# A change to a kernel

A Trainium2 kernel in raw Bass. Each change is traced through the code before it is run; then its result is given, and at the end why.

## The inputs

From the reference program:

~~~python
kernel_name = 'mk_flamingo_gated_d2_seqx_r4_d2bd43'
~~~

The reference program's inputs, by name, type and shape:

~~~text
x: float32 [128, 128, 256]
ctx_1024: float32 [128, 128, 256]
mask_BxSxS2_ik1: int32 [128, 128, 128]
g_xattn: float32 [2]
g_ffn: float32 [2]
L0_ffn_kernel: bfloat16 [256, 256]
L0_ffn_input_scale: float32 [1]
L0_ffn_kernel_scale: float32 [1]
L0_ffn_bias: bfloat16 [256]
L1_xattn_Wq: float32 [256, 256]
L1_xattn_bq: float32 [256]
L1_xattn_Wk: float32 [256, 256]
L1_xattn_bk: float32 [256]
L1_xattn_Wv: float32 [256, 256]
L1_xattn_bv: float32 [256]
L1_xattn_Wo: float32 [256, 256]
L1_xattn_bo: float32 [256]
L1_ffn_weight: float32 [256, 256]
L1_ffn_gamma: float32 [256]
L1_ffn_beta: float32 [256]
~~~

## The kernel

This version passes the check below. Parts that the changes do not touch are left out, as marked.

~~~python
from contextlib import ExitStack
import concourse.bass as bass
from concourse import mybir
FP32 = mybir.dt.float32
BF16 = mybir.dt.bfloat16
I32 = mybir.dt.int32
U32 = mybir.dt.uint32
ALU = mybir.AluOpType
ACT = mybir.ActivationFunctionType
AX = mybir.AxisListType
P = 128
D = 256
H = 16
DH = D // H
G = 4
HG = H // G
DC = D // P
BLK = P // DH
SHIFT_ROW = 7 * DH
VW = DH + 1
RING = 4
UNROLL = 2 * RING
EPS = 1e-5
SCALE = float(DH) ** -0.5
MASKED = -float(2 ** 32)
ROUND = 1.5 * 2.0 ** 23
# ... lines 27 to 32 stand in the diff
def build(nc, x, ctx, mask, g_xattn, g_ffn, f8_kernel, in_scale, kernel_scale, f8_bias,
          wq, bq, wk, bk, wv, bv, wo, bo, w_tern, gamma, beta, out):
    NB = x.shape[0]
    x_d = x.rearrange("b s d -> s b d")
    ctx_d = ctx.rearrange("b s d -> s b d")
# ... lines 38 to 42 left out
    with stack:
        def sb(name, shape, dt):
            return stack.enter_context(nc.sbuf_tensor(name, shape, dt))
        def ps(name, shape, dt):
            return stack.enter_context(nc.psum_tensor(name, shape, dt))
        def sem(name):
            return stack.enter_context(nc.semaphore(name))
        X = sb("X", [P, NB * D], FP32)
        identf = sb("identf", [P, P], FP32)
        ident = sb("ident", [P, P], BF16)
        gate = sb("gate", [P, 4], FP32)
        scales = sb("scales", [P, 4], FP32)
        inv_sk = sb("inv_sk", [P, 1], FP32)
        f8_bias_bc = sb("f8_bias_bc", [P, D], BF16)
        f8_w = sb("f8_w", [P, DC, D], BF16)
# ... lines 58 to 66 left out
        eps_col = sb("eps_col", [P, 2], FP32)
        zeros = sb("zeros", [P, D], BF16)
        stat4 = sb("stat4", [P, NB, 2], FP32)
        rstd4 = sb("rstd4", [P, NB], FP32)
        absmax = sb("absmax", [P, NB], FP32)
        QK = [sb(f"QK{n}", [P, G, 2, HG * DH], FP32) for n in range(RING)]
        parts = [sb(f"parts{n}", [P, G * 2 * HG, BLK, DH], BF16) for n in range(2)]
        stk = [sb(f"stk{n}", [P, 2, H, P], BF16) for n in range(2)]
# ... lines 75 to 80 stand in the diff
        stat = [sb(f"stat{n}", [P, 2], FP32) for n in range(RING)]
        rstd = [sb(f"rstd{n}", [P, 2], FP32) for n in range(RING)]
        stat_f = [sb(f"stat_f{n}", [P, 2], FP32) for n in range(2)]
        rstd_f = [sb(f"rstd_f{n}", [P, 2], FP32) for n in range(2)]
        nmax = sb("nmax", [P, H], FP32)
        shift = sb("shift", [P, 2 * H], BF16)
        shift_T = sb("shift_T", [2 * H, P], BF16)
# ... lines 88 to 120 stand in the diff
        consts_in = sem("consts_in")
        weights_in = sem("weights_in")
        ident_made = sem("ident_made")
# ... lines 124 to 127 left out
        tern_tot = sem("tern_tot")
        tern_made = sem("tern_made")
        setup_done = sem("setup_done")
# ... lines 131 to 137 stand in the diff
        rstd_made = sem("rstd_made")
        xn_made = sem("xn_made")
        high_made = sem("high_made")
        rest_made = sem("rest_made")
        mid_made = sem("mid_made")
        low_made = sem("low_made")
        v_made = sem("v_made")
        parts_made = sem("parts_made")
        stack_T = sem("stack_T")
        stack_out = sem("stack_out")
        max_scores = sem("max_scores")
        max_read = sem("max_read")
        shift_made = sem("shift_made")
        shift_Td = sem("shift_Td")
        shift_out = sem("shift_out")
        shift_in = sem("shift_in")
        scores = sem("scores")
        probs_made = sem("probs_made")
        attn_made = sem("attn_made")
        attn_out = sem("attn_out")
        attn_back = sem("attn_back")
        attn_read = sem("attn_read")
# ... lines 160 to 166 stand in the diff
        fq_T = sem("fq_T")
        fq_out = sem("fq_out")
        fy_made = sem("fy_made")
        slot_used = sem("slot_used")
        ctx_used = sem("ctx_used")
        mask_used = sem("mask_used")
        in_Td = sem("in_Td")
        in_out = sem("in_out")
# ... lines 175 to 198 left out
        def part(n, b, which=None):
# ... lines 200 to 206 left out
        def steps(run, lo, hi, first, last, engine, close=lambda: None):
            def outside(i):
                run(i, i % RING, lambda off: 0 <= i + off < NB)
                close()
            for i in range(lo, first):
                outside(i)
            with engine.Fori(first, last - UNROLL + 1, UNROLL) as i:
                for k in range(UNROLL):
                    run(i + k, (first + k) % RING, lambda off: True)
# ... lines 216 to 227 stand in the diff
            return t[:, b:b + 1] if isinstance(b, int) else t[:, bass.ds(b, 1)]
        @block.sync
        def _(sp):
            for tile, src in ((gate[:, 0:2], rows(g_xattn)), (gate[:, 2:4], rows(g_ffn)),
                              (scales[:, 0:1], rows(in_scale)), (scales[:, 1:2], rows(kernel_scale)),
# ... lines 233 to 236 left out
                              (gamma_bc[:, :], rows(gamma)), (beta_bc[:, :], rows(beta))):
                sp.dma_start(tile, src).then_inc(consts_in, 16)
            for n, w in enumerate((wq, wk, wv, wo, w_tern)):
# ... lines 240 to 265 stand in the diff
                if live(4):
                    if live(2):
                        sp.wait_ge(ctx_used, 1)
                        sp.sem_inc(ctx_used, -1)
                    s = k % 2
                    sp.dma_start(ctx_t[s], at(ctx_d, i + 4)).then_inc(ctx_in[s], 16)
                    if live(2):
                        sp.wait_ge(mask_used, 1)
                        sp.sem_inc(mask_used, -1)
                    sp.dma_start(mask_t[k % 2], at(mask_d, i + 4)).then_inc(mask_in[k % 2], 16)
# ... lines 276 to 292 left out
        def _(pool):
            own = [0]
            def mine(ins):
                own[0] += 1
                ins.then_inc(pool_own, 1)
            def settle():
                pool.wait_ge(pool_own, own[0])
            def hand_back():
                mine(pool.drain())
                pool.wait_ge(pool_own, own[0])
                pool.sem_inc(pool_own, -own[0])
                own[0] = 0
            mine(nc.gpsimd.memset(ident[:, :], 0.0))
            mine(nc.gpsimd.memset(identf[:, :], 0.0))
            settle()
            for m in (ident, identf):
                nc.gpsimd.affine_select(out=m[:, :], in_=m[:, :], compare_op=ALU.not_equal, fill=1.0, base=0,
                                        pattern=[[-1, P]], channel_multiplier=1).then_inc(ident_made, 1)
# ... lines 311 to 316 stand in the diff
            def inverse_root(dst, tmp, var):
                mine(nc.gpsimd.tensor_tensor(tmp, var, eps_col[:, 0:1], ALU.add))
                settle()
                return nc.gpsimd.tensor_tensor(dst, tmp, eps_col[:, 1:2], ALU.pow)
            def split_parts(k2, k4):
                pool.wait_ge(high_made, 1)
                pool.sem_inc(high_made, -1)
                nc.gpsimd.tensor_tensor(rest[:, :].rearrange("p (h d) -> p h d", d=DH),
                                        QK[k4][:, :, :, :].rearrange("p g w (h d) -> p (g w h) d", d=DH),
                                        part(k2, 0), ALU.subtract).then_inc(rest_made, 1)
            def split_low(k2):
                pool.wait_ge(mid_made, 1)
                pool.sem_inc(mid_made, -1)
# ... lines 330 to 374 stand in the diff
                if live(-3):
                    pool.wait_ge(fstats_made, 1)
                    pool.sem_inc(fstats_made, -1)
                    s = (k + 1) % 2
                    inverse_root(rstd_f[s][:, 0:1], rstd_f[s][:, 1:2], stat_f[s][:, 1:2]).then_inc(frstd_made, 1)
                if live(3):
                    pool.wait_ge(stats_made, 1)
                    pool.sem_inc(stats_made, -1)
                    s = (k + 3) % RING
                    inverse_root(rstd[s][:, 0:1], rstd[s][:, 1:2], stat[s][:, 1:2]).then_inc(rstd_made, 1)
# ... lines 385 to 409 left out
        def _(act):
# ... lines 411 to 419 left out
            def copy_stack(k2, g, bank=None):
                act.wait_ge(stack_T, g + 1)
                bank = g % 2 if bank is None else bank
                nc.scalar.activation(stk[k2][:, :, g * HG:(g + 1) * HG, :].rearrange("p w h t -> p w (h t)"),
                                     bank_tb[bank].rearrange("p (w n) -> p w n", w=2), ACT.Copy).then_inc(stack_out, 1)
            def exp_group(g):
                act.wait_ge(scores, g + 1)
                nc.scalar.activation(probs[g % 2][:, :, :], bank_exp[g % 2][:, :, :], ACT.Exp,
                                     scale=SCALE).then_inc(probs_made, 1)
            def copy_shift():
                act.wait_ge(shift_Td, 1)
                act.sem_inc(shift_Td, -1)
                nc.scalar.activation(shift_T[:, :], bank_xb[0][0:2 * H, 0:P], ACT.Copy).then_inc(shift_out, 1)
            def copy_attn():
                act.wait_ge(attn_made, 1)
                act.sem_inc(attn_made, -1)
                nc.scalar.activation(attn_T[:, :, :].rearrange("p g t -> p (g t)"), bank_o[:, :], ACT.Copy)\
                  .then_inc(attn_out, 1)
            def high(k2, k4):
                nc.scalar.activation(part(k2, 0), QK[k4][:, :, :, :].rearrange("p g w (h d) -> p (g w h) d", d=DH),
                                     ACT.Copy).then_inc(high_made, 1)
            def mid(k2):
                act.wait_ge(rest_made, 1)
# ... lines 443 to 487 stand in the diff
                if live(2):
                    act.wait_ge(in_Td, 1)
                    act.sem_inc(in_Td, -1)
                    nc.scalar.activation(in_T[:, :, :].rearrange("p c t -> p (c t)"), bank_t[1][:, :], ACT.Copy)\
                      .then_inc(in_out, 1)
# ... lines 493 to 543 left out
        def _(vec):
            own = [0]
            def mine(ins):
                own[0] += 1
                ins.then_inc(vec_own, 1)
                return own[0]
            def settle(n=None):
                vec.wait_ge(vec_own, own[0] if n is None else n)
            def hand_back():
                mine(vec.drain())
                vec.wait_ge(vec_own, own[0])
                vec.sem_inc(vec_own, -own[0])
                own[0] = 0
# ... lines 557 to 573 stand in the diff
                mine(v.tensor_scalar(e, e, F8_LEAST, F8_ROUND, ALU.max, ALU.mult))
                settle()
                mine(v.tensor_tensor(t, t, e, ALU.add))
                settle()
                return v.tensor_tensor(dst, t, e, ALU.subtract)
            for c in range(DC):
                mine(v.tensor_scalar(ff_t[:, :], f8_w[:, c, :], inv_sk[:, :], None, ALU.mult))
                settle()
                mine(round_f8(attn[:, :], ff_t[:, :], ff_e[:, :]))
                settle()
                mine(v.scalar_tensor_tensor(ff_e[:, :], attn[:, :], -1.0, attn[:, :], ALU.mult, ALU.max))
                settle()
# ... lines 586 to 591 stand in the diff
            vec.wait_ge(weights_in, 16 * 5)
            wt = X[:, (NB - 2) * D:NB * D]
            absw = rest[:, :]
            mine(v.scalar_tensor_tensor(absw, wt, -1.0, wt, ALU.mult, ALU.max))
            settle()
            v.reduce_sum(nmax[:, 0:1], absw, AX.X).then_inc(tern_sum, 1)
# ... lines 598 to 623 left out
            def normed(dst, b, mean, rs):
                return v.tensor_scalar(dst, xs(b), mean, rs, ALU.subtract, ALU.mult)
# ... lines 626 to 637 left out
            def max_group(g):
                vec.wait_ge(max_scores, g + 1)
                last = v.tensor_reduce(nmax[:, g * HG:(g + 1) * HG], bank_max[g % 2][:, :, :], axis=AX.X,
                                       op=ALU.max, negate=True)
                if g < G - 2:
                    last.then_inc(max_read, 1)
                else:
                    mine(last)
            def shift_high():
                vec.sem_inc(max_scores, -G)
                settle()
                return mine(v.tensor_copy(shift[:, 0:H], nmax[:, :]))
            def shift_low(n_hi):
                settle(n_hi)
                v.tensor_tensor(shift[:, H:2 * H], nmax[:, :], shift[:, 0:H], ALU.subtract).then_inc(shift_made, 1)
            bank_oh = bank_o[:, :].rearrange("p (h c) -> p h c", h=H)
            def attn_normed():
# ... lines 655 to 761 stand in the diff
                view = lambda t: t.rearrange("p (g n) -> p g n", g=G)
                if live(2):
                    n_bias = mine(v.tensor_scalar(ff_e[:, :], bqk_bc[:, 0, :], mask_s[s2][:, 2:3], None, ALU.mult))
# ... lines 765 to 892 left out
        def _(pe):
# ... lines 894 to 947 left out
            def stack_group(k2, g, bank, copied, signal=stack_T):
                if copied:
                    pe.wait_ge(stack_out, copied)
                for w in range(2):
                    for j in range(HG):
                        n = w * HG + j
                        last = nc.tensor.transpose(
# ... lines 955 to 957 left out
            def shift_transpose():
                pe.wait_ge(shift_made, 1)
                pe.sem_inc(shift_made, -1)
                pe.wait_ge(max_read, G - 2)
                pe.sem_inc(max_read, -(G - 2))
                nc.tensor.transpose(bank_xb[0][0:2 * H, 0:P], shift[:, :], ident[:, :]).then_inc(shift_Td, 1)
            def attn_transpose():
                pe.wait_ge(attn_out, 1)
                pe.sem_inc(attn_out, -1)
# ... lines 967 to 1033 stand in the diff
                here, nxt, last4 = k % 2, (k + 1) % 2, (k + 3) % RING
                if live(0):
                    pe.wait_ge(last_out, 1)
                    pe.sem_inc(last_out, -1)
                if live(2):
                    s = k % 2
                    pe.wait_ge(xn_made, 1)
                    pe.sem_inc(xn_made, -1)
                    pe.wait_ge(ctx_in[s], 16)
                    pe.sem_inc(ctx_in[s], -16)
                    for n in range(2 * DC):
                        src = (xn, ctx_t[s])[n // DC]
# ... lines 1046 to 1164 left out
~~~

## The check

Each version is built for the chip and then run in the instruction-level simulator with its race detector on. The run must end, and the outputs must be finite and agree with the reference within bounds. A version can fail by a data race, a semaphore race, a deadlock, NaN or inf, wrong values, a read of memory that it has not written, or a refusal by the build. The simulator fills memory that was never written with NaN and refuses most reads of bytes that still belong to an earlier tile.

## Change 1, to the kernel above

~~~diff
--- before.py
+++ after.py
@@ -27,6 +27,8 @@
 F8_ROUND = 1.5 * 2.0 ** 20
 F8_LEAST = 2.0 ** -6
 F8_MOST = 448.0
+F8_UP = 9.0 / 8.0 * 2.0 ** 119
+F8_DOWN = 2.0 ** -115
 EXPONENT = 0x7F800000
 QMAX = 127.0
 THRESHOLD = 0.7
@@ -75,6 +77,19 @@
         rest = sb("rest", [P, 2 * D], FP32)
         V = [sb(f"V{n}", [P, H, VW], FP32) for n in range(RING)]
         probs = [sb(f"probs{n}", [P, HG, P], FP32) for n in range(2)]
+        U = [t[:, :, :, :].rearrange("p g w n -> p (g w n)").rearrange("p (c t) -> p c t", c=4) for t in QK]
+        UM = [parts[n // 2][:, n % 2 * 16:n % 2 * 16 + 16, :, :].rearrange("p a b d -> p (a b d)").bitcast(FP32)
+              .rearrange("p (c e t) -> p c e t", c=4, e=2) for n in range(RING)]
+        a_probs = [stk[0][:, n, :, :].rearrange("p h t -> p (h t)").bitcast(FP32)
+                   .rearrange("p (h t) -> p h t", h=H // 2) for n in range(2)]
+        spare = stk[1][:, :, :, :].rearrange("p w h t -> p (w h t)").bitcast(FP32)
+        a_t, a_e = spare[:, 0:2 * D], spare[:, 2 * D:4 * D]
+        a_ctx = [spare[:, (4 + n) * D:(5 + n) * D] for n in range(RING)]
+        a_xn = [rest[:, n * D:(n + 1) * D] for n in range(2)]
+        probs_b = [t[:, :, :].rearrange("p h t -> p (h t)").bitcast(BF16) for t in probs]
+        sh = probs_b[0][:, 0:4 * P]
+        ones_b = probs_b[0][:, 4 * P:5 * P]
+        sh_T = probs_b[1][:, 0:4 * P]
         attn_T = sb("attn_T", [P, G, P], FP32)
         st6 = sb("st6", [P, 6], FP32)
         st6f = sb("st6f", [P, 6], FP32)
@@ -88,33 +103,40 @@
         rden = sb("rden", [P, H], FP32)
         attn = sb("attn", [P, D], FP32)
         ff_xy = sb("ff_xy", [P, 2, D], BF16)
-        ff_x, ff_y = ff_xy[:, 0, :], ff_xy[:, 1, :]
         ff_t = sb("ff_t", [P, D], FP32)
         ff_e = sb("ff_e", [P, D], FP32)
-        ff_q = [sb(f"ff_q{n}", [P, D], BF16) for n in range(2)]
-        ff_qT = sb("ff_qT", [P, DC, P], BF16)
-        ff_top = sb("ff_top", [P, 1], FP32)
-        ff_ok = sb("ff_ok", [P, 2], FP32)
-        ff_out = sb("ff_out", [P, 1], FP32)
+        a_y = ff_t[:, :].bitcast(BF16).rearrange("p (b n) -> p b n", b=2)
+        ff_qq = sb("ff_qq", [P, 2, D], BF16)
+        ff_q = [ff_qq[:, n, :] for n in range(2)]
+        ff_qT2 = sb("ff_qT2", [P, 2 * DC, P], BF16)
+        ff_qT = ff_qT2[:, 0:DC, :]
+        heads_eo = sb("heads_eo", [P, 2], FP32)
+        a_stat = sb("a_stat", [P, 2, 4, 2], FP32)
+        a_rstd = sb("a_rstd", [P, 2, 4], FP32)
+        a_shift = sb("a_shift", [P, 2, 4], FP32)
+        a_var = sb("a_var", [P, 4], FP32)
+        zero_col = sb("zero_col", [P, 1], FP32)
         xn = ff_xy[:, :, :].rearrange("p c n -> p (c n)").bitcast(FP32)
         ctx_t = [QK[2][:, :, :, :].rearrange("p g w n -> p (g w n)")[:, n * D:(n + 1) * D] for n in range(2)]
         in_T = QK[3][:, :, :, :].rearrange("p g w n -> p g (w n)")
         attn_nT = in_T[:, 0:DC, :]
         c_x = [t[:, :, :, :].rearrange("p g w n -> p (g w n)")[:, 0:D] for t in QK]
         c_q = [t[:, :, :, :].rearrange("p g w n -> p (g w n)")[:, D:2 * D] for t in QK]
-        mask_t = [ff_q[n][:, :].bitcast(I32) for n in range(2)]
+        mask_t = [ff_q[n].bitcast(I32) for n in range(2)]
         mask_z = zeros[:, 0:P]
         mask_b = [f8_w[:, n // 2, n % 2 * P:(n % 2 + 1) * P] for n in range(RING)]
         mask_T = [f8_bias_bc[:, n * P:(n + 1) * P] for n in range(2)]
         mask_s = [sb(f"mask_s{n}", [P, 3], FP32) for n in range(RING)]
-        bank_max = [ps(f"bank_max{n}", [P, HG, P], FP32) for n in range(2)]
-        bank_exp = [ps(f"bank_exp{n}", [P, HG, P], FP32) for n in range(2)]
+        max_pair = ps("bank_max", [P, 2, HG, P], FP32)
+        exp_pair = ps("bank_exp", [P, 2, HG, P], FP32)
+        bank_max = [max_pair[:, n, :, :] for n in range(2)]
+        bank_exp = [exp_pair[:, n, :, :] for n in range(2)]
         bank_t = [ps(f"bank_t{n}", [P, 512], FP32) for n in range(2)]
         bank_o = ps("bank_o", [P, 512], FP32)
         bank_m = ps("bank_m", [P, 512], FP32)
         bank_tb = [b[:, :].bitcast(BF16) for b in bank_t]
         bank_mb = bank_m[:, :].bitcast(BF16)
-        bank_xb = [b[:, :, :].rearrange("p h t -> p (h t)").bitcast(BF16) for b in bank_max]
+        bank_xb = [b.rearrange("p h t -> p (h t)").bitcast(BF16) for b in bank_max]
         scratch = stk[0][:, :, :, :].rearrange("p w h t -> p (w h t)").bitcast(FP32)
         ones = stk[1][:, :, :, :].rearrange("p w h t -> p (w h t)").bitcast(FP32)[:, 0:P]
         block = stack.enter_context(nc.Block())
@@ -131,7 +153,7 @@
         pass_ends = [sem(f"pass_end{n}") for n in range(3)]
         pool_own = sem("pool_own")
         vec_own = sem("vec_own")
-        x_in = [sem(f"x_in{n}") for n in range(RING)]
+        x_in = [sem(f"x_in{n}") for n in range(UNROLL)]
         ctx_in = [sem(f"ctx_in{n}") for n in range(RING)]
         mask_in = [sem(f"mask_in{n}") for n in range(2)]
         stats_made = sem("stats_made")
@@ -160,7 +182,10 @@
         fstats_made = sem("fstats_made")
         frstd_made = sem("frstd_made")
         grid_made = sem("grid_made")
-        fq_round = sem("fq_round")
+        norm_made = sem("norm_made")
+        fx_made = sem("fx_made")
+        m_made = sem("m_made")
+        y_out = sem("y_out")
         attn_x = sem("attn_x")
         x_added = sem("x_added")
         fq_made = sem("fq_made")
@@ -216,12 +241,28 @@
                 close()
             for i in range(last, hi):
                 outside(i)
-        A_LO, A_HI, A_FIRST, A_LAST = -4, NB + 4, 3, 3 + (NB - 8) // UNROLL * UNROLL
+        def steps_a(run, engine, close=lambda: None):
+            def outside(i):
+                run(i, i % UNROLL, lambda off: 0 <= i + off < NB)
+                close()
+            for i in range(A_LO, A_FIRST):
+                outside(i)
+            with engine.Fori(A_FIRST, A_LAST - UNROLL + 1, UNROLL) as i:
+                for k in range(UNROLL):
+                    run(i + k, (A_FIRST + k) % UNROLL, lambda off: True)
+                close()
+            for i in range(A_LAST, A_HI):
+                outside(i)
+        A_LO, A_HI, A_FIRST, A_LAST = -6, NB + 5, 6, 6 + (NB - 12) // UNROLL * UNROLL
         B_LO, B_HI, B_FIRST, B_LAST = -4, NB + 4, 4, 4 + (NB - 8) // UNROLL * UNROLL
         def xs(b):
             if isinstance(b, int):
                 return X[:, b * D:(b + 1) * D]
             return X[:, bass.ds(b * D, D)]
+        def xs2(b):
+            if isinstance(b, int):
+                return X[:, b * D:(b + 2) * D]
+            return X[:, bass.ds(b * D, 2 * D)]
         def at(t, b):
             return t[:, b, :] if isinstance(b, int) else t[:, bass.ds(b, 1), :].rearrange("p o n -> p (o n)")
         def col(t, b, w=1):
@@ -240,26 +281,22 @@
                 sp.dma_start(X[:, (NB - 10 + 2 * n) * D:(NB - 8 + 2 * n) * D].rearrange("p (c n) -> p c n", c=DC),
                              w.rearrange("(c p) n -> p c n", p=P)).then_inc(weights_in, 16)
             def step_a(i, k, live):
-                if live(4):
-                    if live(0):
+                if live(3):
+                    if live(-1):
                         sp.wait_ge(slot_used, 1)
                         sp.sem_inc(slot_used, -1)
-                    s = k % RING
-                    sp.dma_start(xs(i + 4), at(x_d, i + 4)).then_inc(x_in[s], 16)
-                    sp.dma_start(QK[s][:, :, 1, :], at(ctx_d, i + 4).rearrange("p (g n) -> p g n", g=G))\
-                      .then_inc(ctx_in[s], 16)
-                if live(0):
-                    sp.wait_ge(shift_out, 1)
-                    sp.sem_inc(shift_out, -1)
-                    sp.dma_start(stk[k % 2][SHIFT_ROW:SHIFT_ROW + 2, 0, :, :], shift_T[:, :]).then_inc(shift_in, 16)
+                    s = (k + 3) % RING
+                    sp.dma_start(a_ctx[s], at(ctx_d, i + 3)).then_inc(ctx_in[s], 16)
+                if live(6):
+                    sp.dma_start(xs(i + 6), at(x_d, i + 6)).then_inc(x_in[(k + 6) % UNROLL], 16)
             for i in range(A_LO, A_FIRST):
-                step_a(i, i % RING, lambda off, i=i: 0 <= i + off < NB)
+                step_a(i, i % UNROLL, lambda off, i=i: 0 <= i + off < NB)
             sp.wait_ge(tern_made, 1)
             with sp.Fori(A_FIRST, A_LAST - UNROLL + 1, UNROLL) as i:
                 for k in range(UNROLL):
-                    step_a(i + k, (A_FIRST + k) % RING, lambda off: True)
+                    step_a(i + k, (A_FIRST + k) % UNROLL, lambda off: True)
             for i in range(A_LAST, A_HI):
-                step_a(i, i % RING, lambda off, i=i: 0 <= i + off < NB)
+                step_a(i, i % UNROLL, lambda off, i=i: 0 <= i + off < NB)
             sp.drain().then_inc(pass_ends[0], 1)
             sp.wait_ge(pass_ends[0], 5)
             def step_b(i, k, live):
@@ -311,6 +348,10 @@
             mine(nc.gpsimd.memset(eps_col[:, 0:1], EPS))
             mine(nc.gpsimd.memset(eps_col[:, 1:2], -0.5))
             mine(nc.gpsimd.memset(zeros[:, :], 0.0))
+            mine(nc.gpsimd.memset(zero_col[:, :], 0.0))
+            mine(nc.gpsimd.memset(sh, 0.0))
+            mine(nc.gpsimd.memset(ones_b, 1.0))
+            mine(nc.gpsimd.memset(a_stat[:, :, :, :], 1.0))
             for v in V:
                 mine(nc.gpsimd.memset(v[:, :, :], 1.0))
             settle()
@@ -330,45 +371,51 @@
                 nc.gpsimd.tensor_tensor(part(k2, 2), rest[:, :].rearrange("p (h d) -> p h d", d=DH),
                                         part(k2, 1), ALU.subtract).then_inc(low_made, 1)
             def step_a(i, k, live):
-                if live(2):
-                    split_parts(k % 2, (k + 2) % RING)
-                if live(-3):
+                odd = k % 2 == 1
+                if odd and live(-5):
                     pool.wait_ge(grid_made, 1)
                     pool.sem_inc(grid_made, -1)
-                    mine(nc.gpsimd.tensor_tensor(ff_t[:, :], ff_t[:, :], ff_e[:, :], ALU.add))
+                    mine(nc.gpsimd.tensor_tensor(a_t, a_t, a_e, ALU.add))
                     settle()
-                    mine(nc.gpsimd.tensor_tensor(ff_q[(k + 1) % 2][:, :], ff_t[:, :], ff_e[:, :], ALU.subtract))
-                    settle()
-                    pool.sem_inc(fq_made, 1)
-                    pool.sem_inc(fq_round, 1)
+                    nc.gpsimd.tensor_tensor(ff_qq[:, :, :].rearrange("p b n -> p (b n)"), a_t, a_e, ALU.subtract)\
+                      .then_inc(fq_made, 1)
+                if live(1):
+                    s = (k + 1) % RING
+                    pool.wait_ge(in_out, 1)
+                    pool.sem_inc(in_out, -1)
+                    mine(nc.gpsimd.tensor_scalar(UM[s][:, :, 0, :], U[s], heads_eo[:, 0:1], 0.0, ALU.mult, ALU.add))
+                    nc.gpsimd.tensor_scalar(UM[s][:, :, 1, :], U[s], heads_eo[:, 1:2], 0.0, ALU.mult, ALU.add)\
+                      .then_inc(m_made, 1)
+                    v_ins = nc.gpsimd.tensor_scalar(V[s][:, :, 0:DH], a_ctx[s].rearrange("p (h d) -> p h d", d=DH),
+                                                    gate[:, 0:1], 0.0, ALU.mult, ALU.add)
+                    if live(5):
+                        mine(v_ins)
+                        settle()
+                        pool.sem_inc(v_made, 1)
+                        pool.sem_inc(slot_used, 1)
+                    else:
+                        v_ins.then_inc(v_made, 1)
                 if live(-2):
                     pool.wait_ge(attn_x, 1)
                     pool.sem_inc(attn_x, -1)
                     pool.sem_inc(attn_read, 1)
                     nc.gpsimd.tensor_tensor(xs(i - 2), xs(i - 2), attn[:, :], ALU.add).then_inc(x_added, 1)
-                if live(2):
-                    split_low(k % 2)
-                if live(-2):
-                    pool.wait_ge(fstats_made, 1)
-                    pool.sem_inc(fstats_made, -1)
-                    s = k % 2
-                    inverse_root(rstd_f[s][:, 0:1], rstd_f[s][:, 1:2], stat_f[s][:, 1:2]).then_inc(frstd_made, 1)
-                if live(3):
+                if odd and (live(3) or live(-3)):
+                    s = k // 2 % 2
                     pool.wait_ge(stats_made, 1)
                     pool.sem_inc(stats_made, -1)
-                    s = (k + 3) % RING
-                    inverse_root(rstd[s][:, 0:1], rstd[s][:, 1:2], stat[s][:, 1:2]).then_inc(rstd_made, 1)
-                if live(2):
-                    s = (k + 2) % RING
-                    mine(nc.gpsimd.tensor_tensor(V[s][:, :, 0:DH],
-                                                 QK[s][:, :, 1, :].rearrange("p g (h d) -> p g h d", d=DH),
-                                                 zeros[:, :].rearrange("p (g h d) -> p g h d", d=DH, g=G),
-                                                 ALU.add))
+                    mine(nc.gpsimd.tensor_tensor(a_var[:, :], a_stat[:, s, :, 1],
+                                                 eps_col[:, 0:1].broadcast_to([P, 4]), ALU.add))
+                    mine(nc.gpsimd.tensor_tensor(a_shift[:, s, :], zero_col[:, 0:1].broadcast_to([P, 4]),
+                                                 a_stat[:, s, :, 0], ALU.subtract))
                     settle()
-                    pool.sem_inc(v_made, 1)
-                    pool.sem_inc(slot_used, 1)
+                    mine(nc.gpsimd.tensor_tensor(a_rstd[:, s, :], a_var[:, :],
+                                                 eps_col[:, 1:2].broadcast_to([P, 4]), ALU.pow))
+                    settle()
+                    nc.gpsimd.tensor_tensor(a_shift[:, s, :], a_shift[:, s, :], a_rstd[:, s, :], ALU.mult)\
+                      .then_inc(norm_made, 1)
             hand_back()
-            steps(step_a, A_LO, A_HI, A_FIRST, A_LAST, pool, hand_back)
+            steps_a(step_a, pool, hand_back)
             pool.drain().then_inc(pass_ends[0], 1)
             pool.wait_ge(pass_ends[0], 5)
             def step_b(i, k, live):
@@ -443,45 +490,51 @@
                 act.sem_inc(rest_made, -1)
                 nc.scalar.activation(part(k2, 1), rest[:, :].rearrange("p (h d) -> p h d", d=DH), ACT.Copy)\
                   .then_inc(mid_made, 1)
+            def exp_pair_of(n):
+                act.wait_ge(scores, 1)
+                act.sem_inc(scores, -1)
+                nc.scalar.activation(a_probs[n], exp_pair[:, :, :, :].rearrange("p i h t -> p (i h) t"), ACT.Exp,
+                                     scale=SCALE).then_inc(probs_made, 1)
+            def normed(dst, b, s, n):
+                return nc.scalar.activation(dst, xs(b), ACT.Identity, bias=a_shift[:, s, n:n + 1],
+                                            scale=a_rstd[:, s, n:n + 1])
             def step_a(i, k, live):
-                if live(2):
-                    act.wait_ge(xn_made, 1)
-                    act.sem_inc(xn_made, -1)
-                    s = (k + 2) % RING
-                    act.wait_ge(ctx_in[s], 16)
-                    act.sem_inc(ctx_in[s], -16)
-                    high(k % 2, s)
-                if live(-1):
-                    exp_group(0)
-                if live(-1):
-                    exp_group(1)
-                if live(2):
-                    mid(k % 2)
-                if live(1):
-                    copy_stack((k + 1) % 2, 0)
-                if live(1):
-                    copy_stack((k + 1) % 2, 1)
-                if live(-3):
+                odd = k % 2 == 1
+                if live(-1):
+                    act.wait_ge(shift_Td, 1)
+                    act.sem_inc(shift_Td, -1)
+                    nc.scalar.activation(sh_T, bank_tb[1][:, 0:4 * P], ACT.Copy).then_inc(shift_out, 1)
+                if live(1):
+                    act.wait_ge(in_Td, 1)
+                    act.sem_inc(in_Td, -1)
+                    nc.scalar.activation(U[(k + 1) % RING].rearrange("p c t -> p (c t)"), bank_t[0][:, :], ACT.Copy)\
+                      .then_inc(in_out, 1)
+                if live(-1):
+                    exp_pair_of(1)
+                if odd and live(-5):
                     act.wait_ge(fq_T, 1)
                     act.sem_inc(fq_T, -1)
-                    nc.scalar.activation(ff_qT[:, :, :].rearrange("p c t -> p (c t)"), bank_mb[:, 0:D],
-                                         ACT.Copy).then_inc(fq_out, 1)
-                if live(-1):
-                    exp_group(2)
-                if live(1):
-                    copy_stack((k + 1) % 2, 2)
-                if live(0):
-                    copy_shift()
-                if live(-1):
-                    exp_group(3)
-                if live(1):
-                    copy_stack((k + 1) % 2, 3)
-                if live(-1):
-                    act.sem_inc(scores, -G)
+                    nc.scalar.activation(ff_qT2[:, :, :].rearrange("p c t -> p (c t)"), bank_tb[1][:, 4 * P:8 * P],
+                                         ACT.Copy, scale=F8_UP).then_inc(fq_out, 1)
+                if not odd and (live(2) or live(-4)):
+                    act.wait_ge(norm_made, 1)
+                    act.sem_inc(norm_made, -1)
+                s = (k // 2 + 1) % 2
+                if live(2):
+                    normed(a_xn[k % 2], i + 2, s, 2 + k % 2).then_inc(xn_made, 1)
+                if not odd and live(-4):
+                    normed(ff_xy[:, 0, :], i - 4, s, 0)
+                    normed(ff_xy[:, 1, :], i - 3, s, 1).then_inc(fx_made, 1)
+                if live(-1):
+                    exp_pair_of(0)
+                if odd and live(-5):
+                    act.wait_ge(fy_made, 1)
+                    act.sem_inc(fy_made, -1)
+                    nc.scalar.activation(a_y.rearrange("p b n -> p (b n)"), bank_m[:, :], ACT.Copy,
+                                         scale=scales[:, 3:4]).then_inc(y_out, 1)
+                if live(-1):
                     copy_attn()
-                if live(1):
-                    act.sem_inc(stack_T, -G)
-            steps(step_a, A_LO, A_HI, A_FIRST, A_LAST, act)
+            steps_a(step_a, act)
             act.drain().then_inc(pass_ends[0], 1)
             act.wait_ge(pass_ends[0], 5)
             def step_b(i, k, live):
@@ -557,17 +610,16 @@
             v = nc.vector
             mine(v.memset(ones, 1.0))
             mine(v.memset(bank_o[:, :], 0.0))
-            for n in range(2):
-                p7 = parts[n][:, :, 7, :].rearrange("p (g w h) d -> p g w h d", g=G, w=2)
-                mine(v.memset(parts[n][:, :, 7, :], 0.0))
-                settle()
-                for g in range(G):
-                    mine(v.memset(p7[:, g, 1, :, 0:2], 1.0))
             vec.wait_ge(consts_in, 16 * 12)
             mine(v.reciprocal(scales[:, 2:3], scales[:, 0:1]))
             mine(v.reciprocal(inv_sk[:, :], scales[:, 1:2]))
             mine(v.tensor_tensor(scales[:, 3:4], scales[:, 0:1], scales[:, 1:2], ALU.mult))
             settle()
+            mine(v.tensor_scalar(scales[:, 3:4], scales[:, 3:4], 1.0 / (F8_UP * F8_DOWN), None, ALU.mult))
+            vec.wait_ge(ident_made, 2)
+            eo = identf[:, :].rearrange("p (a e d) -> p a e d", e=2, d=DH)
+            for e in range(2):
+                mine(v.tensor_reduce(heads_eo[:, e:e + 1], eo[:, :, e, :], axis=AX.XY, op=ALU.max))
             def round_f8(dst, t, e):
                 mine(v.tensor_scalar(e.bitcast(U32), t.bitcast(U32), EXPONENT, None, ALU.bitwise_and))
                 settle()
@@ -586,6 +638,7 @@
                 mine(v.tensor_scalar(ff_e[:, :], ff_e[:, :], F8_MOST, None, ALU.is_le))
                 settle()
                 mine(v.reciprocal(ff_t[:, :], ff_e[:, :]))
+                mine(v.tensor_scalar(attn[:, :], attn[:, :], F8_DOWN, None, ALU.mult))
                 settle()
                 mine(v.scalar_tensor_tensor(f8_w[:, c, :], ff_t[:, :], 0.0, attn[:, :], ALU.mult, ALU.add))
                 settle()
@@ -655,107 +708,81 @@
                 return v.tensor_tensor(attn[:, :].rearrange("p (h d) -> p h d", d=DH), bank_oh[:, :, 0:DH],
                                        rden[:, :].rearrange("p (h o) -> p h o", o=1).broadcast_to([P, H, DH]),
                                        ALU.mult)
+            sh_v = sh.rearrange("p (b i r) -> p i b r", b=4, i=4)
+            def max_pair_of(n):
+                vec.wait_ge(max_scores, 1)
+                vec.sem_inc(max_scores, -1)
+                return v.tensor_reduce(nmax[:, n * H // 2:(n + 1) * H // 2],
+                                       max_pair[:, :, :, :].rearrange("p i h t -> p (i h) t"), axis=AX.X,
+                                       op=ALU.max, negate=True)
             def step_a(i, k, live):
-                here, nxt = k % 2, (k + 1) % 2
-                if live(0):
-                    max_group(0)
-                    max_group(1)
-                if live(3):
-                    s = (k + 3) % RING
-                    vec.wait_ge(x_in[s], 16)
-                    vec.sem_inc(x_in[s], -16)
-                    n_bn = mine(v.bn_stats(st6[:, :], xs(i + 3)))
+                odd = k % 2 == 1
+                s = k // 2 % 2
+                if live(0):
+                    max_pair_of(0).then_inc(max_read, 1)
                 if live(-2):
                     vec.wait_ge(attn_back, 1)
                     vec.sem_inc(attn_back, -1)
                     n_rden = mine(v.reciprocal(rden[:, :], bank_oh[:, :, DH]))
-                if live(0):
-                    max_group(2)
-                if live(-2):
-                    settle(n_rden)
-                    n_rden = mine(v.tensor_scalar(rden[:, :], rden[:, :], gate[:, 0:1], None, ALU.mult))
-                if live(3):
-                    settle(n_bn)
-                    v.bn_aggr(stat[s][:, :], st6[:, :]).then_inc(stats_made, 1)
+                if live(4):
+                    vec.wait_ge(x_in[(k + 4) % UNROLL], 16)
+                    vec.sem_inc(x_in[(k + 4) % UNROLL], -16)
+                    n_bn = mine(v.bn_stats(st6[:, :], xs(i + 4)))
                 if live(-2):
                     settle(n_rden)
                     attn_normed().then_inc(attn_x, 1)
-                if live(0):
-                    max_group(3)
-                    n_hi = shift_high()
-                if live(-3):
-                    vec.wait_ge(fq_round, 1)
-                    vec.sem_inc(fq_round, -1)
-                    n_top = mine(v.tensor_reduce(ff_top[:, :], ff_q[nxt][:, :], axis=AX.X, op=ALU.max,
-                                                 apply_absolute_value=True))
-                if live(0):
-                    shift_low(n_hi)
-                if live(-3):
-                    settle(n_top)
-                    n_top = mine(v.tensor_scalar(ff_ok[:, 0:1], ff_top[:, :], F8_MOST, None, ALU.is_le))
+                if live(4):
+                    settle(n_bn)
+                    mine(v.bn_aggr(a_stat[:, s, 2 + k % 2, :], st6[:, :]))
+                if not odd and live(-6):
+                    vec.wait_ge(y_out, 1)
+                    vec.sem_inc(y_out, -1)
+                    n_y = mine(v.tensor_tensor(a_y, a_y, f8_bias_bc[:, :].rearrange("p (b n) -> p b n", b=1)
+                                               .broadcast_to([P, 2, D]), ALU.add))
+                    settle(n_y)
+                    mine(v.scalar_tensor_tensor(xs2(i - 6), a_y.rearrange("p b n -> p (b n)"), gate[:, 2:3],
+                                                xs2(i - 6), ALU.mult, ALU.add))
+                if live(0):
+                    n_max = mine(max_pair_of(1))
+                    settle(n_max)
+                    n_hi = mine(v.tensor_copy(sh_v[:, :, :, 0], nmax[:, :].rearrange("p (i b) -> p i b", i=4)))
                 if live(-2):
                     vec.wait_ge(x_added, 1)
                     vec.sem_inc(x_added, -1)
                     n_bn = mine(v.bn_stats(st6f[:, :], xs(i - 2)))
-                if live(-3):
-                    settle(n_top)
-                    n_top = mine(v.reciprocal(ff_ok[:, 1:2], ff_ok[:, 0:1]))
+                if live(0):
+                    settle(n_hi)
+                    v.tensor_tensor(sh_v[:, :, :, 1], nmax[:, :].rearrange("p (i b) -> p i b", i=4),
+                                    sh_v[:, :, :, 0], ALU.subtract).then_inc(shift_made, 1)
                 if live(-2):
                     settle(n_bn)
-                    v.bn_aggr(stat_f[here][:, :], st6f[:, :]).then_inc(fstats_made, 1)
-                copies = parts_copies(here) if live(2) else []
-                if live(2):
-                    vec.wait_ge(low_made, 1)
-                    vec.sem_inc(low_made, -1)
-                    copies[0]()
-                if live(-3):
-                    settle(n_top)
-                    n_top = mine(v.tensor_scalar(ff_out[:, :], ff_ok[:, 1:2], 0.0, scales[:, 3:4],
-                                                 ALU.mult, ALU.add))
-                if live(2):
-                    copies[1]()
-                if live(-3):
-                    vec.wait_ge(fy_made, 1)
-                    vec.sem_inc(fy_made, -1)
-                    settle(n_top)
-                    n_y = mine(v.tensor_scalar(ff_y, bank_m[:, D:2 * D], ff_out[:, :], None, ALU.mult))
-                if live(2):
-                    copies[2]()
-                if live(-3):
-                    settle(n_y)
-                    n_y = mine(v.tensor_tensor(ff_y, ff_y, f8_bias_bc[:, :], ALU.add))
-                if live(-2):
-                    vec.wait_ge(frstd_made, 1)
-                    vec.sem_inc(frstd_made, -1)
-                    n = mine(normed(ff_x, i - 2, stat_f[here][:, 0:1], rstd_f[here][:, 0:1]))
-                if live(3):
-                    s = (k + 3) % RING
-                    vec.wait_ge(rstd_made, 1)
-                    vec.sem_inc(rstd_made, -1)
-                    normed(QK[s][:, :, 0, :], i + 3, stat[s][:, 0:1], rstd[s][:, 0:1]).then_inc(xn_made, 1)
-                if live(-3):
-                    settle(n_y)
-                    mine(v.scalar_tensor_tensor(xs(i - 3), ff_y, gate[:, 2:3], xs(i - 3), ALU.mult, ALU.add))
-                if live(-2):
-                    settle(n)
-                    n = mine(v.tensor_scalar(ff_t[:, :], ff_x, scales[:, 2:3], None, ALU.mult))
-                if live(2):
-                    copies[3]()
-                if live(-2):
-                    settle(n)
-                    n = mine(v.tensor_scalar(ff_e[:, :].bitcast(U32), ff_t[:, :].bitcast(U32), EXPONENT, None,
-                                             ALU.bitwise_and))
-                if live(2):
-                    copies[4]()
-                if live(-2):
-                    settle(n)
-                    v.tensor_scalar(ff_e[:, :], ff_e[:, :], F8_LEAST, F8_ROUND, ALU.max, ALU.mult)\
-                     .then_inc(grid_made, 1)
-                if live(2):
-                    copies[5]().then_inc(parts_made, 1)
-            steps(step_a, A_LO, A_HI, A_FIRST, A_LAST, vec, hand_back)
+                    last = v.bn_aggr(a_stat[:, s, k % 2, :], st6f[:, :])
+                    if odd:
+                        last.then_inc(stats_made, 1)
+                    else:
+                        mine(last)
+                elif odd and live(4):
+                    settle()
+                    vec.sem_inc(stats_made, 1)
+                if not odd and live(-4):
+                    vec.wait_ge(fx_made, 1)
+                    vec.sem_inc(fx_made, -1)
+                    mine(v.tensor_scalar(a_t, ff_xy[:, :, :].rearrange("p b n -> p (b n)"), scales[:, 2:3], None,
+                                         ALU.mult))
+                    settle()
+                    mine(v.tensor_scalar(a_e.bitcast(U32), a_t.bitcast(U32), EXPONENT, None, ALU.bitwise_and))
+                    settle()
+                    v.tensor_scalar(a_e, a_e, F8_LEAST, F8_ROUND, ALU.max, ALU.mult).then_inc(grid_made, 1)
+            steps_a(step_a, vec, hand_back)
             vec.drain().then_inc(pass_ends[0], 1)
             vec.wait_ge(pass_ends[0], 5)
+            for n in range(2):
+                p7 = parts[n][:, :, 7, :].rearrange("p (g w h) d -> p g w h d", g=G, w=2)
+                mine(v.memset(parts[n][:, :, 7, :], 0.0))
+                settle()
+                for g in range(G):
+                    mine(v.memset(p7[:, g, 1, :, 0:2], 1.0))
+            hand_back()
             def step_b(i, k, live):
                 here, nxt = k % 2, (k + 1) % 2
                 s2, s3 = (k + 2) % RING, (k + 3) % RING
@@ -967,67 +994,98 @@
                 for g in range(G):
                     last = nc.tensor.transpose(bank_o[:, g * P:(g + 1) * P], attn_T[:, g, :], identf[:, :])
                 last.then_inc(attn_back, 1)
+            def fill(n, now, before):
+                lo, hi = 2 * n, 2 * (1 - n)
+                if before is not None:
+                    for r in (hi, hi + 1):
+                        mm(exp_pair[:, r % 2, :, :], ones_b[32 * r:32 * r + 32, :],
+                           sh_T[32 * r:32 * r + 32, :], start=True, stop=False, skip_group_check=True)
+                for c in range(DC):
+                    if now is not None:
+                        for r in (lo, lo + 1):
+                            last = mm(max_pair[:, r % 2, 2 * c:2 * c + 2, :], U[now][32 * r:32 * r + 32, c, :],
+                                      UM[now][32 * r:32 * r + 32, DC + c, :, :],
+                                      start=True, stop=True, skip_group_check=True)
+                        if c == DC - 1:
+                            last.then_inc(max_scores, 1)
+                    if before is not None:
+                        for r in (hi, hi + 1):
+                            last = mm(exp_pair[:, r % 2, 2 * c:2 * c + 2, :], U[before][32 * r:32 * r + 32, DC + c, :],
+                                      UM[before][32 * r:32 * r + 32, c, :, :],
+                                      start=False, stop=True, skip_group_check=True)
+                        if c == DC - 1:
+                            last.then_inc(scores, 1)
+            def weigh_pair(k4, n):
+                pe.wait_ge(probs_made, 1)
+                pe.sem_inc(probs_made, -1)
+                for c in range(DC):
+                    for j in range(HG):
+                        r, e = 2 * n + j // 2, j % 2
+                        last = mm(bank_o[32 * j:32 * j + VW, (2 * c + n) * P:(2 * c + n + 1) * P],
+                                  V[k4][:, 8 * c + 2 * r + e, :], a_probs[n][:, r % 2 * HG + 2 * c + e, :],
+                                  start=True, stop=True)
+                return last
             def step_a(i, k, live):
-                here, nxt, last4 = k % 2, (k + 1) % 2, (k + 3) % RING
-                if live(0):
-                    pe.wait_ge(stack_out, G)
-                    pe.sem_inc(stack_out, -G)
-                    max_group(here, 0)
-                    max_group(here, 1)
-                if live(-1):
-                    pe.wait_ge(shift_in, 16)
-                    pe.sem_inc(shift_in, -16)
+                odd = k % 2 == 1
+                now, last4 = k % RING, (k + 3) % RING
+                if live(0):
+                    pe.wait_ge(m_made, 1)
+                    pe.sem_inc(m_made, -1)
+                if live(-1):
+                    pe.wait_ge(shift_made, 1)
+                    pe.sem_inc(shift_made, -1)
+                    for b in range(4):
+                        last = nc.tensor.transpose(bank_tb[1][:, b * P:(b + 1) * P], sh[:, b * P:(b + 1) * P],
+                                                   ident[:, :])
+                    last.then_inc(shift_Td, 1)
+                if live(1):
+                    s = (k + 1) % RING
+                    pe.wait_ge(xn_made, 1)
+                    pe.sem_inc(xn_made, -1)
+                    pe.wait_ge(ctx_in[s], 16)
+                    pe.sem_inc(ctx_in[s], -16)
+                    for n in range(2 * DC):
+                        src = (a_xn[(k + 1) % 2], a_ctx[s])[n // DC]
+                        last = nc.tensor.transpose(bank_t[0][:, n * P:(n + 1) * P],
+                                                   src[:, (n % DC) * P:(n % DC + 1) * P], identf[:, :])
+                    last.then_inc(in_Td, 1)
+                if live(-1):
+                    pe.wait_ge(shift_out, 1)
+                    pe.sem_inc(shift_out, -1)
+                fill(0, now if live(0) else None, last4 if live(-1) else None)
+                if live(-2):
+                    attn_transpose()
+                if odd and live(-5):
+                    pe.wait_ge(fq_made, 1)
+                    pe.sem_inc(fq_made, -1)
+                    for n in range(2 * DC):
+                        last = nc.tensor.transpose(bank_tb[1][:, (4 + n) * P:(5 + n) * P],
+                                                   ff_qq[:, n // DC, n % DC * P:(n % DC + 1) * P], ident[:, :])
+                    last.then_inc(fq_T, 1)
+                if live(0):
+                    pe.wait_ge(max_read, 1)
+                    pe.sem_inc(max_read, -1)
+                if live(-1):
+                    pe.wait_ge(probs_made, 1)
+                fill(1, now if live(0) else None, last4 if live(-1) else None)
+                if live(-2):
+                    pe.wait_ge(attn_read, 1)
+                    pe.sem_inc(attn_read, -1)
+                if live(-1):
                     pe.wait_ge(v_made, 1)
                     pe.sem_inc(v_made, -1)
-                    exp_group(nxt, 0)
-                if live(-2):
-                    attn_transpose()
-                if live(-1):
-                    exp_group(nxt, 1)
-                if live(0):
-                    max_group(here, 2)
-                if live(1):
-                    pe.wait_ge(parts_made, 1)
-                    pe.sem_inc(parts_made, -1)
-                    stack_group(nxt, 0, 0, 0)
-                if live(1):
-                    stack_group(nxt, 1, 1, 0)
-                if live(0):
-                    max_group(here, 3)
-                if live(-3):
-                    pe.wait_ge(fq_made, 1)
-                    pe.sem_inc(fq_made, -1)
-                    for c in range(DC):
-                        last = nc.tensor.transpose(bank_mb[:, c * P:(c + 1) * P],
-                                                   ff_q[nxt][:, c * P:(c + 1) * P], ident[:, :])
-                    last.then_inc(fq_T, 1)
-                if live(-2):
-                    pe.wait_ge(attn_read, 1)
-                    pe.sem_inc(attn_read, -1)
-                if live(-1):
-                    weigh_group(last4, 0)
-                    exp_group(nxt, 2)
-                if live(1):
-                    stack_group(nxt, 2, 0, 1)
-                if live(0):
-                    shift_transpose()
-                if live(-3):
+                    weigh_pair(last4, 1)
+                if odd and live(-5):
                     pe.wait_ge(fq_out, 1)
                     pe.sem_inc(fq_out, -1)
-                    for c in range(DC):
-                        last = mm(bank_m[:, D:2 * D], ff_qT[:, c, :], f8_w[:, c, :],
-                                  start=c == 0, stop=c == DC - 1)
+                    for b in range(2):
+                        for c in range(DC):
+                            last = mm(bank_m[:, b * D:(b + 1) * D], ff_qT2[:, DC * b + c, :], f8_w[:, c, :],
+                                      start=c == 0, stop=c == DC - 1)
                     last.then_inc(fy_made, 1)
                 if live(-1):
-                    weigh_group(last4, 1)
-                    exp_group(nxt, 3)
-                if live(1):
-                    stack_group(nxt, 3, 1, 2)
-                if live(-1):
-                    weigh_group(last4, 2)
-                    weigh_group(last4, 3)
-                    pe.sem_inc(probs_made, -G)
-            steps(step_a, A_LO, A_HI, A_FIRST, A_LAST, pe)
+                    weigh_pair(last4, 0).then_inc(attn_made, 1)
+            steps_a(step_a, pe)
             pe.drain().then_inc(pass_ends[0], 1)
             pe.wait_ge(pass_ends[0], 5)
             def step_b(i, k, live):
~~~

### Trace

1. The hunks, in order.
   - Constants: F8_UP and F8_DOWN are added.
   - Aliases: U over QK, UM over parts, a_probs over stk[0], a_t, a_e and a_ctx over stk[1], a_xn over rest, sh, ones_b and sh_T over probs.
   - New tensors: ff_qq, ff_qT2, heads_eo, a_stat, a_rstd, a_shift, a_var, zero_col. PSUM gets max_pair and exp_pair.
   - Semaphores: x_in grows to 8; norm_made, fx_made, m_made and y_out are added; fq_round goes.
   - Loop: steps_a runs from -6 to NB+4, with the dynamic part from 6.
   - SP: x is fetched at offset 6, ctx at offset 3.
   - Pool: four new memsets and a new step_a. ACT, Vector and PE get new step_a bodies. Vector setup is altered, and the parts memsets move behind pass A.

2. Sizes. QK holds 4·2·64 = 512 fp32, which is U's 4·128. Half of parts is 16·128 bf16 = 1024 fp32, which is 4·2·128. spare has 2048 fp32: a_t 0:512, a_e 512:1024, a_ctx 1024:2048. probs_b has 1024 bf16 and sh plus ones_b take 640. PSUM is 2+2+2+1+1 = 8 banks. All fit.

3. Is the head indexing right? U chunk c, partition 32r+16e+d, is head 8c+2r+e. `fill` puts r in bank r%2, column block 2c+e. `weigh_pair` reads a_probs[n] at r%2*4+2c+e with V head 8c+2r+e, and writes bank_o group 2c+n, row block j = 2(r-2n)+e, which is head 4g+j. The sh transpose puts (i, r) on partition 32i+r and b in the column block, matching nmax's (i b). The values line up.

4. Do different row tiles meet in one bank? In fill(0), r=0 and 1 go to max banks 0 and 1, and r=2 and 3 go to exp banks 0 and 1. fill(1) swaps them, behind `pe.wait_ge(max_read, 1)` and `pe.wait_ge(probs_made, 1)`. The exp group opens with a full-bank start=True, then adds on the same row tile. The Trainium skill's PSUM page warns of row tiles writing one bank at once; the waits separate them.

5. probs_made: exp pair 1 brings it to 1, the wait before fill(1) keeps it, weigh_pair(1) subtracts 1, and weigh_pair(0) can pass only on the second increment. It ends at 0. Closed.

6. Stats counts. Vector signals at odd i = -3, -1, 1 through `elif odd and live(4)` and at 3..NB+1 through bn_aggr. Pool waits at odd -3..NB+1. ACT waits for norm_made at even -2..NB+2. For even NB they are equal. The last FFN pair runs at i=NB+2, NB+3 and NB+4, inside A_HI.

7. Slots. slot_used gets increments at i=-1..NB-6, NB-4 of them, and SP waits at i=1..NB-4, also NB-4. The first wait guards ctx item 4 over item 0, which Pool reads at step -1 after in_out, hence after PE's read. x_in[0] is reused for item 8 at SP step 2, after Vector consumed item 0. Whether a later pass counted on the old surplus in slot_used is left out.

8. Cycle hunt in step i, odd. PE takes m_made(i) from Pool i-1, shift_made from Vector i-1 and xn_made from ACT i-1. ACT copies sh_T and U, and PE fills. Pool gets grid_made from Vector i-1, then in_out. Vector gets max_scores and attn_back, then attn_x leads to x_added. PE's attn_read, fq_out and fy_made follow in the same order as ACT's waits. No cycle appears.

9. Reuse of buffers. a_xn[k%2] is rewritten by ACT after in_Td(i), which follows PE's read. a_y in ff_t is rewritten only after Vector's grid_made, which follows its y reads. bank_t[1]'s FFN half is written after shift_out and left before the next sh transposes by fq_out. These close.

10. FP8 scaling: 448·1.125 = 504, times 2^119, is below 2^128, while 480·1.125 = 540 overflows, which replaces the old outlier test. Weights at 2^-9·2^-115 stay normal. The factor is removed by `1.0 / (F8_UP * F8_DOWN)`. No new fault appears for ordinary values.

11. Who writes each new tensor before its first use? heads_eo is written by Vector after `vec.wait_ge(ident_made, 2)` and reaches Pool through stats_made. sh and ones_b are memset by Pool; Vector first writes sh at i=0, after max_scores, which hangs on Pool's m_made. a_stat differs: Pool does `mine(nc.gpsimd.memset(a_stat[:, :, :, :], 1.0))`, and Vector also writes it.

12. Is that memset ordered before Vector's first bn_aggr? Vector's first write is at i=-4: k=4, s=0, `a_stat[:, 0, 2, :]`. Before it, step -4 waits only for x_in[0] and its own vec_own; live(0) and live(-2) are false. The same holds at -3, -2 and -1.

13. Could a setup signal order it? Pool's setup is printed whole. ident_made is raised by the affine_selects, which stand before the a_stat memset. After the memsets comes `settle()`, then only definitions, `hand_back()` and step_a. `mine` and `hand_back` touch pool_own, which Pool waits on and lowers itself. Pool raises nothing for another engine until step -3, where it first waits stats_made, a signal raised after Vector's writes at -4 and -3. Some Vector setup lines are left out, but Pool prints no increment after the memset that they could wait for.

14. Does stats_made order it in reverse? It puts Vector's write before Pool's read, while the memset lies earlier in Pool's program with no edge to Vector. The two writes to a_stat slot 0 are therefore unordered. In time the memset probably comes first, since Vector waits for consts and weights DMAs, so values would likely be right; only an ordering check exposes it. The old Pool memsets (eps_col, zeros, V) show no such Vector write early in pass A.

15. Weighing. Indexing, counts and bank use hold. The a_stat pair has no ordering edge on any schedule and is met at the very start of pass A. The forecast is a data race; the remaining chance of passing rests on a hidden edge or on the detector not seeing it.

Verdict before the run: it fails with a data race (chance of passing: 30 in 100).

### Result

The version failed with a data race.

~~~text
RaceCondition: Single-core race (core 0)
WRITE(a_stat) without proper synchronization with prior op WRITE(a_stat) which is Pool instruction #16, but this WRITE is only synchronized with Pool instructions through #9.
Prior Instruction I-652 :  PL Memset out=[dt.float32@a_stat_set:[[16, 128], [1, 16]]] mode=Const constant=1065353216  update:S[pool_own]++1
Current Instruction I-3268 : DVE BNStatsAggregate wait:S[vec_own]>=1 out=[dt.float32@a_stat_set+4:[[16, 128], [1, 2]]] in=[dt.float32@st6_set:[[6, 128], [1, 6]]]  update:S[vec_own]++1
~~~

## Trying a fix

Steps 12 to 14 found this fault: Pool #16 is the `a_stat` memset, I-3268 is Vector's first `bn_aggr`, and Pool #9 is likely the second affine_select behind `ident_made`. Moving the memset above the `settle()` before those selects lets the existing `ident_made` wait order it.

~~~diff
--- before.py
+++ after.py
@@ -342,4 +342,5 @@
             mine(nc.gpsimd.memset(ident[:, :], 0.0))
             mine(nc.gpsimd.memset(identf[:, :], 0.0))
+            mine(nc.gpsimd.memset(a_stat[:, :, :, :], 1.0))
             settle()
             for m in (ident, identf):
@@ -352,5 +353,4 @@
             mine(nc.gpsimd.memset(sh, 0.0))
             mine(nc.gpsimd.memset(ones_b, 1.0))
-            mine(nc.gpsimd.memset(a_stat[:, :, :, :], 1.0))
             for v in V:
                 mine(nc.gpsimd.memset(v[:, :, :], 1.0))
~~~

The first `settle()` now covers the `a_stat` memset before either affine_select can raise `ident_made`, and Vector waits for 2 before pass A. The number of `mine` calls is unchanged, so `pool_own` stays balanced. The memsets of `sh` and `ones_b` are ordered through `m_made`. The main risk is a second race in the new aliases over `probs`, `rest` and `stk`, whose setup uses are partly left out. Chance of passing: 70 in 100.

The patched version passed the check.

The run confirms that the moved memset removes the reported race and that no other failure shows in the simulator; the patched version was not run on a chip. The patch cures the fault with waits already present and keeps every part of the change; it only makes the affine_selects wait for one more memset. A memset on Vector, beside `mine(v.memset(bank_o[:, :], 0.0))`, would be another place to mend.

## Why change 1 failed

The deciding rule stands in the Trainium skill's architecture page: engines run in parallel, and only semaphores order them. Before the change no such pair was printed: `stat` and `stat_f` held these statistics, and no printed Pool memset touched them.

On a chip nothing forbids a late memset from replacing the statistics with 1.0, so the hazard is real. Vector's wait for input DMAs makes that unlikely in time; not run.

The trace in hindsight. Steps 11 to 14 decided it, and they hold: they name the memset, Vector's first write of the tensor, the missing signal and the reverse direction of `stats_made`. Recounted: NB-4 increments and NB-4 waits on `slot_used`; `norm_made` raised at odd -3 to NB+1 and waited for at even -2 to NB+2, for even NB; 504·2^119 below 2^128.

Step 7 left a later pass's use of `slot_used` to omitted lines, and step 13 allowed for omitted Vector setup lines; the message settles the latter, since no hidden edge reached the memset. The patched version, unchanged apart from the place of the `a_stat` memset, also bears out the indexing and the counts, for the simulator only.

To carry over. When a change adds a setup memset on one engine for a tensor that another engine writes in its first pipeline steps, look for a signal raised after the memset has completed that the writer waits on, directly or through other engines. A signal raised before the memset, or one running only from writer to initialiser after the write, does not order the two writes.
